# A change to a kernel

A Trainium2 kernel in Tile for eight cores. Each change is traced through the code before it is run; then its result is given, and at the end why.

## The inputs

From the reference program:

~~~python
kernel_name = 'mk_xattn_ffn_d1_seqx_r4_71cc5c'
~~~

The reference program's inputs, by name, type and shape, before any split over the cores:

~~~text
x: bfloat16 [4, 1024, 256]
ctx_768: bfloat16 [4, 64, 192]
L0_xattn_Wq: bfloat16 [256, 1024]
L0_xattn_Wk: bfloat16 [192, 1024]
L0_xattn_Wv: bfloat16 [192, 1024]
L0_xattn_Wo: bfloat16 [1024, 256]
L0_xattn_bo: bfloat16 [256]
L0_ffn_gate_w: bfloat16 [8, 256]
L0_ffn_gate_b: bfloat16 [8]
L0_ffn_w1: bfloat16 [8, 256, 352]
L0_ffn_b1: bfloat16 [8, 352]
L0_ffn_w3: bfloat16 [8, 256, 352]
L0_ffn_b3: bfloat16 [8, 352]
L0_ffn_w2: bfloat16 [8, 352, 256]
L0_ffn_b2: bfloat16 [8, 256]
L0_ffn_sw1: bfloat16 [256, 352]
L0_ffn_sb1: bfloat16 [352]
L0_ffn_sw3: bfloat16 [256, 352]
L0_ffn_sb3: bfloat16 [352]
L0_ffn_sw2: bfloat16 [352, 256]
L0_ffn_sb2: bfloat16 [256]
~~~

## The kernel

This version passes the check below.

~~~python
import numpy as np
import ml_dtypes
import concourse.bass as bass
import concourse.tile as tile
from concourse import mybir
from concourse.kernels.custom_comms.mesh import tile_mesh_allgather_device
BF = mybir.dt.bfloat16
F32 = mybir.dt.float32
AF = mybir.ActivationFunctionType
OP = mybir.AluOpType
AX = mybir.AxisListType
D = 256
C = 192
NH = 16
NP = 8
E = 8
HE = 352
NT = 4
TOK = 512
NHALF = 2
HT = NT // NHALF
HTOK = HT * 128
NJ = 25
EPS = 1e-5
def input_shard_spec():
    return {
        "x": (("core_a", "core_b"), "hbm", None),
        "ctx_768": (("core_a", "core_b"), None, None),
    }
def _consts():
    k = np.zeros((128, 176), np.float32)
    k[:, :128] = np.eye(128)
    sel_d = k[:, 128:160].reshape(128, 4, 8)
    sel_d = np.zeros((128, 2, 2, 8), np.float32)
    for g in range(2):
        for s in range(2):
            for c in range(2):
                sel_d[64 * c:64 * c + 64, g, s, 4 * g + 2 * s + c] = 1.0
    k[:, 128:160] = sel_d.reshape(128, 32)
    for i in range(2):
        for p in range(NP):
            k[64 * i + p, 160 + p] = 1.0
            k[64 * i + 8 + p, 160 + p] = 1.0
        for q in range(4):
            k[64 * i + q, 168 + q] = 1.0
        k[64 * i + 8:64 * i + 16, 172] = 1.0
    return k.astype(ml_dtypes.bfloat16)
def kernel(tc, ins, outs):
    nc = tc.nc
    cst_d = nc.inline_tensor(_consts(), name="const_k")
    x_d = ins["x"]
    ctx_d = ins["ctx_768"]
    out = outs[0]
    ENG = mybir.EngineType
    with tc.sbuf_pool(name="wts", bufs=1) as wp, \
            tc.sbuf_pool(name="work", bufs=2) as kp, \
            tc.psum_pool(name="psum", bufs=1) as pp:
        def mm_tile(shape, dtype=F32, name="mm"):
            return pp.tile(shape, dtype, name=name, tag="mm", bufs=7)
        def wt(shape, dtype, name):
            return wp.tile(shape, dtype, name=name)
        ldma = nc.sync.dma_start
        adma = nc.scalar.dma_start
        xs = wt([128, NT, D], BF, "xs")
        cst = wt([128, 176], BF, "cst")
        ident = cst[:, 0:128]
        ctxs = wt([64, C], BF, "ctxs")
        wk = wt([128, 2, 1024], BF, "wk")
        wv = wt([128, 2, 1024], BF, "wv")
        wq = wt([128, 2, 1024], BF, "wq")
        wo = wt([128, NP, D], BF, "wo")
        bob = wt([128, D], BF, "bob")
        gbb = wt([128, E], BF, "gbb")
        gw = wt([8, D], BF, "gw")
        br = wt([64, 128], BF, "br")
        b2x = wt([128, D], BF, "b2x")
        w1s = wt([128, 2, NJ * 128], BF, "w1s")
        w3s = wt([128, 2, NJ * 128], BF, "w3s")
        w2s = wt([128, NJ, D], BF, "w2s")
        ktbd = wt([128, NP, 128], BF, "ktbd")
        epst = wt([128, 1], F32, "epst")
        warm = wt([128, 512], BF, "warm")
        ctxT = wt([128, 2, 64], BF, "ctxT")
        nm = wt([128, NT, 2, 64], BF, "nm")
        rw = wt([128, NT, 2, 64], BF, "rw")
        sel_d = wt([128, 4, 8, 8], BF, "sel_d")
        sel_r = wt([128, NP, 64], BF, "sel_r")
        sel_w = wt([128, 4, 128], BF, "sel_w")
        lom = wt([128, 1], F32, "lom")
        ebase = wt([128, 16], F32, "ebase")
        nhalf = wt([128, 2], F32, "nhalf")
        gT = wt([128, 2, E], BF, "gT")
        bT = wt([128, 64], F32, "bT")
        vT = wt([128, NP, 64], BF, "vT")
        bmat = wt([128, 2, 2, 2, D], BF, "bmat")
        xf = wt([128, NT, D], F32, "x1")
        H2 = range(NHALF)
        xnT = [wt([128, 2, HTOK], BF, "xnT%d" % h) for h in H2]
        xn2T = [wt([128, 2, HTOK], BF, "xn2T%d" % h) for h in H2]
        xloT = [wt([128, 2, HTOK], BF, "xloT%d" % h) for h in H2]
        qT = [wt([128, NP, HTOK], BF, "qT%d" % h) for h in H2]
        mT = [wt([128, HTOK], BF, "mT%d" % h) for h in H2]
        PT = [wt([128, 2, 2, 2, HTOK], BF, "PT%d" % h) for h in H2]
        PN = [wt([128, 2, 2, 2, HTOK], BF, "PN%d" % h) for h in H2]
        rT = [wt([128, HTOK], BF, "rT%d" % h) for h in H2]
        rwT = [wt([128, HTOK], BF, "rwT%d" % h) for h in H2]
        rwB = [wt([128, E, HTOK], BF, "rwB%d" % h) for h in H2]
        every = wp.tile([128, 8, NT * D], BF, name="every")
        mine = wp.tile([128, NT * D], BF, name="mine")
        vcopy = nc.vector.tensor_copy
        acopy = nc.scalar.copy
        xv = x_d[0].rearrange("(p t) d -> p t d", t=NT)
        ldma(out=xs[:, 0:2, :], in_=xv[:, 0:2, :])
        def loads():
            ldma(out=wk[:, 0, :], in_=ins["L0_xattn_Wk"][0:128, :])
            ldma(out=wk[0:64, 1, :], in_=ins["L0_xattn_Wk"][128:192, :])
            ldma(out=xs[:, 2:4, :], in_=xv[:, 2:4, :])
            ldma(out=wq[:], in_=ins["L0_xattn_Wq"].rearrange("(k p) h -> p k h", p=128))
            ldma(out=wv[:, 0, :], in_=ins["L0_xattn_Wv"][0:128, :])
            ldma(out=wv[0:64, 1, :], in_=ins["L0_xattn_Wv"][128:192, :])
            ldma(out=bob[:], in_=ins["L0_xattn_bo"][None, :].to_broadcast([128, D]))
            ldma(out=wo[:], in_=ins["L0_xattn_Wo"].rearrange("(k p) h -> p k h", p=128))
            ldma(out=gbb[:], in_=ins["L0_ffn_gate_b"][None, :].to_broadcast([128, E]))
            ldma(out=gw[:], in_=ins["L0_ffn_gate_w"][:, :])
            ldma(out=w3s[:, :, 2816:3168], in_=ins["L0_ffn_sw3"].rearrange("(k p) h -> p k h", p=128))
            ldma(out=w1s[:, :, 2816:3168], in_=ins["L0_ffn_sw1"].rearrange("(k p) h -> p k h", p=128))
            ldma(out=w2s[:, 22:24, :], in_=ins["L0_ffn_sw2"][0:256, :].rearrange("(k p) h -> p k h", p=128))
            ldma(out=w2s[0:96, 24, :], in_=ins["L0_ffn_sw2"][256:352, :])
            ldma(out=br[0:22, :], in_=ins["L0_ffn_b1"][:, :].flatten().rearrange("(t p) -> t p", p=128))
            ldma(out=br[22:24, :], in_=ins["L0_ffn_sb1"][0:256].rearrange("(t p) -> t p", p=128))
            ldma(out=br[24:25, 0:96], in_=ins["L0_ffn_sb1"][256:352][None, :])
            ldma(out=br[25:47, :], in_=ins["L0_ffn_b3"][:, :].flatten().rearrange("(t p) -> t p", p=128))
            ldma(out=br[47:49, :], in_=ins["L0_ffn_sb3"][0:256].rearrange("(t p) -> t p", p=128))
            ldma(out=br[49:50, 0:96], in_=ins["L0_ffn_sb3"][256:352][None, :])
            w2f = ins["L0_ffn_w2"][:, :, :].rearrange("e h d -> (e h) d").rearrange("(t p) d -> p t d", p=128)
            for e in range(E):
                for (src, dst) in (("L0_ffn_w3", w3s), ("L0_ffn_w1", w1s)):
                    ldma(out=dst[:, :, e * HE:(e + 1) * HE],
                         in_=ins[src][e].rearrange("(k p) h -> p k h", p=128))
                if e % 2 == 1:
                    lo, hi = [(0, 6), (6, 11), (11, 17), (17, 22)][e // 2]
                    ldma(out=w2s[:, lo:hi, :], in_=w2f[:, lo:hi, :])
                if e == 1:
                    for i in range(2):
                        ldma(out=b2x[64 * i:64 * i + 4, :], in_=ins["L0_ffn_b2"][4 * i:4 * i + 4, :])
                    ldma(out=b2x[4:5, :], in_=ins["L0_ffn_sb2"][None, :])
        def transpose(out_ap, in_ap, n):
            nc.tensor.transpose(out_ap, in_ap, ident[0:n, 0:n])
        def warmup(n):
            for _ in range(n):
                pw = mm_tile([128, 512], F32, "pw")
                nc.tensor.matmul(pw[:], lhsT=warm[:, 0:128], rhs=warm[:], start=True, stop=True)
        def proj(w, name):
            ps = mm_tile([128, NP, 64], F32, name)
            for p in range(NP):
                for k in range(2):
                    nc.tensor.matmul(ps[:, p, :], lhsT=w[:, k, p * 128:(p + 1) * 128], rhs=ctxT[:, k, :], start=(k == 0), stop=(k == 1))
            return ps
        class LN:
            def __init__(self, src, name):
                self.src, self.name = src, name
                self.st = kp.tile([128, HT, 6], F32, name=name + "_st")
                self.mv = kp.tile([128, HT, 2], F32, name=name + "_mv")
                self.rs = kp.tile([128, HT], F32, name=name + "_rs")
            def stats(self, t):
                nc.vector.bn_stats(self.st[:, t, :], self.src(t))
            def aggr(self):
                for t in range(HT):
                    nc.vector.bn_aggr(self.mv[:, t, :], self.st[:, t, :])
            def rstd_act(self):
                lv = kp.tile([128, HT], F32, name=self.name + "_lv")
                nc.scalar.activation(lv[:], self.mv[:, :, 1], AF.Ln, bias=epst[:, 0:1])
                nc.scalar.activation(self.rs[:], lv[:], AF.Exp, scale=-0.5)
            def rstd_pool(self):
                ve = kp.tile([128, HT], F32, name=self.name + "_ve")
                nc.vector.tensor_scalar_add(ve[:], self.mv[:, :, 1], EPS)
                nc.gpsimd.tensor_tensor(self.rs[:], ve[:], nhalf[:], OP.pow)
            def norm(self, eng, dst, t):
                eng.tensor_scalar(dst, self.src(t), self.mv[:, t, 0:1], self.rs[:, t:t + 1], OP.subtract, OP.mult)
        def tr(ph, src, t):
            for k in range(2):
                transpose(ph[:, k, t * 128:(t + 1) * 128], src[:, t, k * 128:(k + 1) * 128], 128)
        def q_proj(hf, engs):
            for q in range(4):
                ps = mm_tile([128, 2, HTOK], F32, "psq")
                for i in range(2):
                    p = 2 * q + i
                    for k in range(2):
                        nc.tensor.matmul(ps[:, i, :], lhsT=wq[:, k, p * 128:(p + 1) * 128], rhs=xnT[hf][:, k, :], start=(k == 0), stop=(k == 1))
                engs[q](qT[hf][:, 2 * q:2 * q + 2, :], ps[:])
        def s_max(hf):
            for g in range(2):
                for t in range(HT):
                    ps = mm_tile([128, 4, 2, 64], F32, "pss")
                    for j in range(4):
                        p = 4 * g + j
                        nc.tensor.matmul(ps[:, j], lhsT=qT[hf][:, p, t * 128:(t + 1) * 128], rhs=ktbd[:, p, :], start=True, stop=True)
                    nc.vector.tensor_reduce(nm[:, hf * HT + t, :, 4 * g:4 * g + 4], ps[:].rearrange("p j i k -> p i j k"), AX.X, OP.max, negate=True)
        def m_t(hf):
            pm = mm_tile([128, HTOK], BF, "pm")
            for t in range(HT):
                transpose(pm[:, t * 128:(t + 1) * 128], nm[:, hf * HT + t].rearrange("p i j -> p (i j)"), 128)
            vcopy(mT[hf][:], pm[:])
        def s_t(hf, g):
            ps = [mm_tile([128, 2, HTOK], F32, "pst%d" % i) for i in range(2)]
            for s in range(2):
                for kind in range(2):
                    for c in range(2):
                        for i in range(2):
                            p = 4 * g + 2 * s + c
                            r = slice(64 * i, 64 * i + 64)
                            o = ps[i][64 * c:64 * c + 64, s, :]
                            if kind == 0:
                                nc.tensor.matmul(o, lhsT=sel_r[r, p, :], rhs=mT[hf][r, :], start=True, stop=False)
                            else:
                                nc.tensor.matmul(o, lhsT=ktbd[r, p, r], rhs=qT[hf][r, p, :], start=False, stop=True)
            for i in range(2):
                nc.scalar.activation(PT[hf][:, g, i], ps[i][:], AF.Exp, scale=0.125)
        def den(hf):
            pd = mm_tile([128, HTOK], F32, "pd")
            n = 0
            for g in range(2):
                for s in range(2):
                    for i in range(2):
                        nc.tensor.matmul(pd[64 * i:64 * i + 64, :], lhsT=sel_d[:, 2 * g + s].rearrange("p a b -> p (a b)"), rhs=PT[hf][:, g, i, s, :], start=(n == 0), stop=(n == 3))
                    n += 1
            ld = kp.tile([128, HTOK], F32, name="ld")
            nc.scalar.activation(ld[:], pd[:], AF.Ln)
            r32 = kp.tile([128, HTOK], F32, name="r32")
            nc.scalar.activation(r32[:], ld[:], AF.Exp, scale=-1.0)
            return r32
        def r_split(hf, r32):
            hi = kp.tile([128, HTOK], BF, name="rhi")
            nc.vector.tensor_scalar_mul(hi[:], r32[:], lom[:, 0:1])
            nc.vector.tensor_tensor(rT[hf][:], r32[:], hi[:], OP.subtract)
        def bcast(hf, g):
            ps = [mm_tile([128, 2, HTOK], F32, "psr%d" % i) for i in range(2)]
            for s in range(2):
                for c in range(2):
                    for i in range(2):
                        p = 4 * g + 2 * s + c
                        r = slice(64 * i, 64 * i + 64)
                        nc.tensor.matmul(ps[i][64 * c:64 * c + 64, s, :], lhsT=sel_r[r, p, :], rhs=rT[hf][r, :], start=True, stop=True)
            return ps
        def pn(hf, g, i, ps):
            nc.vector.tensor_tensor(PN[hf][:, g, i], PT[hf][:, g, i], ps[i][:], OP.mult)
        def prep_b(g, engs):
            ps = [mm_tile([128, 2, D], F32, "psb%d" % i) for i in range(2)]
            for s in range(2):
                for c in range(2):
                    for i in range(2):
                        p = 4 * g + 2 * s + c
                        r = slice(64 * i, 64 * i + 64)
                        nc.tensor.matmul(ps[i][64 * c:64 * c + 64, s, :], lhsT=vT[r, p, :], rhs=wo[r, p, :], start=True, stop=True)
            for i in range(2):
                engs[i](bmat[:, g, i], ps[i][:])
        def y_out(hf, t):
            py = mm_tile([128, D], F32, "py")
            n = 0
            for g in range(2):
                for i in range(2):
                    for s in range(2):
                        nc.tensor.matmul(py[:], lhsT=PN[hf][:, g, i, s, t * 128:(t + 1) * 128], rhs=bmat[:, g, i, s, :], start=(n == 0), stop=(n == 7))
                        n += 1
            return py
        def x1_add(hf, t, py):
            nc.vector.tensor_tensor(xf[:, hf * HT + t, :], py[:], xf[:, hf * HT + t, :], OP.add)
        def logits(hf):
            pr = mm_tile([128, HT, E], F32, "pr")
            for t in range(HT):
                for n, (src, k) in enumerate([(xn2T, 0), (xn2T, 1), (xloT, 0), (xloT, 1)]):
                    nc.tensor.matmul(pr[:, t, :], lhsT=src[hf][:, k, t * 128:(t + 1) * 128], rhs=gT[:, k, :], start=(n == 0), stop=(n == 3))
            return pr
        def softmax_in(pr):
            mx = kp.tile([128, HT], F32, name="mx")
            nc.vector.tensor_reduce(mx[:], pr[:], AX.X, OP.max)
            lg = kp.tile([128, HT, E], F32, name="lg")
            nc.vector.tensor_tensor(lg[:], pr[:], mx[:].unsqueeze(2).to_broadcast([128, HT, E]), OP.subtract)
            return lg
        def exp_act(lg):
            ex = kp.tile([128, HT, E], F32, name="ex")
            nc.scalar.activation(ex[:], lg[:], AF.Exp)
            return ex
        def exp_pool(lg):
            ex = kp.tile([128, HT, E], F32, name="ex")
            nc.gpsimd.tensor_tensor(ex[:], ebase[:].rearrange("p (t e) -> p t e", t=HT), lg[:], OP.pow)
            return ex
        def top2(hf, ex):
            sm = kp.tile([128, HT], F32, name="sm")
            nc.vector.reduce_sum(sm[:], ex[:], AX.X)
            ri = kp.tile([128, HT], F32, name="ri")
            nc.vector.reciprocal(ri[:], sm[:])
            sc = kp.tile([128, HT, E], F32, name="sc")
            nc.vector.tensor_tensor(sc[:], ex[:], ri[:].unsqueeze(2).to_broadcast([128, HT, E]), OP.mult)
            bi = kp.tile([128, HT, E], F32, name="bi")
            nc.vector.tensor_tensor(bi[:], sc[:], gbb[:].unsqueeze(1).to_broadcast([128, HT, E]), OP.add)
            m8 = kp.tile([128, HT, 8], F32, name="m8")
            for t in range(HT):
                nc.vector.max(m8[:, t, :], bi[:, t, :])
            for t in range(HT):
                nc.vector.scalar_tensor_tensor(
                    rw[:, hf * HT + t, :, 0:4], bi[:, t, :].rearrange("p (i q) -> p i q", i=2), m8[:, t, 1:2],
                    sc[:, t, :].rearrange("p (i q) -> p i q", i=2), OP.is_ge, OP.mult)
        def rw_t(hf):
            prw = mm_tile([128, HTOK], BF, "prw")
            for t in range(HT):
                transpose(prw[:, t * 128:(t + 1) * 128], rw[:, hf * HT + t].rearrange("p i j -> p (i j)"), 128)
            vcopy(rwT[hf][:], prw[:])
        def rw_b(hf, r2, engs):
            ps = [mm_tile([128, 2, HTOK], F32, "psw%d" % i) for i in range(2)]
            for z in range(2):
                for i in range(2):
                    r = slice(64 * i, 64 * i + 64)
                    nc.tensor.matmul(ps[i][:, z, :], lhsT=sel_w[r, 2 * r2 + z, :], rhs=rwT[hf][r, :], start=True, stop=True)
            for i in range(2):
                e0 = 4 * i + 2 * r2
                engs[i](rwB[hf][:, e0:e0 + 2, :], ps[i][:])
        def hsize(j):
            return 96 if j == 24 else 128
        def ffn_mm(hf, j):
            m, c0 = hsize(j), j * 128
            ab = mm_tile([128, 2, HTOK], F32, "ab")
            for i, w in ((1, w3s), (0, w1s)):
                for k in range(2):
                    nc.tensor.matmul(ab[0:m, i, :], lhsT=w[:, k, c0:c0 + m], rhs=xn2T[hf][:, k, :], start=(k == 0), stop=(k == 1))
            return ab
        def ffn_u(j, ab):
            m = hsize(j)
            u = kp.tile([128, HTOK], BF, name="u", bufs=4)
            nc.scalar.activation(u[0:m], ab[0:m, 1, :], AF.Identity, bias=bT[0:m, 25 + j:26 + j])
            return u
        def ffn_v(j, ab, u):
            m = hsize(j)
            v = kp.tile([128, HTOK], BF, name="v", bufs=6)
            nc.vector.scalar_tensor_tensor(v[0:m], ab[0:m, 0, :], bT[0:m, j:j + 1], u[0:m], OP.add, OP.mult)
            return v
        def ffn_s(j, v):
            m = hsize(j)
            s = kp.tile([128, HTOK], BF, name="s", bufs=14)
            nc.scalar.activation(s[0:m], v[0:m], AF.Silu)
            return s
        acc = {}
        def ffn_w(hf, j, s):
            if j >= 22:
                return s
            c0 = j * 128
            w_ = kp.tile([128, HTOK], BF, name="w", bufs=3)
            p0 = 0
            while p0 < 128:
                e = (c0 + p0) // HE
                p1 = min(128, (e + 1) * HE - c0, 64 if p0 == 32 else 128)
                nc.vector.tensor_tensor(w_[p0:p1], s[p0:p1], rwB[hf][p0:p1, e, :], OP.mult)
                p0 = p1
            return w_
        def ffn_down(hf, j, w_, first, last):
            m = hsize(j)
            if first:
                acc[hf] = pp.tile([128, HT, D], F32, name="py2", tag="acc", bufs=1)
            py = acc[hf]
            for t in range(HT):
                nc.tensor.matmul(py[:, t, :], lhsT=w_[0:m, t * 128:(t + 1) * 128], rhs=w2s[0:m, j, :], start=first and t == 0, stop=last and t == HT - 1, skip_group_check=True)
        def ffn_bias(hf):
            for t in range(HT):
                nc.tensor.matmul(acc[hf][:, t, :], lhsT=rwT[hf][:, t * 128:(t + 1) * 128], rhs=b2x[:], start=False, stop=False, skip_group_check=True)
        def finish(hf):
            h = slice(hf * HT, hf * HT + HT)
            nc.vector.tensor_tensor(mine[:, hf * HT * D:(hf + 1) * HT * D].rearrange("p (t d) -> p t d", t=HT), acc[hf][:], xf[:, h, :], OP.add)
        with tc.manual_schedule(engines={ENG.PE, ENG.Activation, ENG.DVE, ENG.Pool}):
            nc.vector.memset(warm[:], 0.0)
            nc.scalar.preload_act_table_set("natural_log_exp_and_others")
            adma(out=cst[:], in_=cst_d[:, :])
            adma(out=ctxs[:], in_=ctx_d[0])
            nc.vector.memset(epst[:], EPS)
            nc.vector.memset(ctxT[64:128, 1, :], 0.0)
            nc.vector.memset(wk[64:128, 1, :], 0.0)
            nc.gpsimd.memset(ktbd[:], 0.0)
            nc.gpsimd.memset(wv[64:128, 1, :], 0.0)
            nc.gpsimd.memset(br[:], 0.0)
            nc.gpsimd.memset(b2x[:], 0.0)
            nc.gpsimd.memset(nm[:], 0.0)
            nc.gpsimd.memset(rw[:], 0.0)
            nc.gpsimd.memset(rw[:, :, 0, 4:5], 1.0)
            nc.gpsimd.memset(ebase[:], float(np.e))
            nc.gpsimd.memset(nhalf[:], -0.5)
            loads()
            gcopy = nc.gpsimd.tensor_copy
            gcopy(sel_r[:], cst[:, 160:168].unsqueeze(2).to_broadcast([128, NP, 64]))
            gcopy(sel_d[:], cst[:, 128:160].rearrange("p (a j) -> p a j", a=4).unsqueeze(2).to_broadcast([128, 4, 8, 8]))
            gcopy(lom[:], cst[:, 172:173])
            gcopy(sel_w[:], cst[:, 168:172].unsqueeze(2).to_broadcast([128, 4, 128]))
            for hf in H2:
                h = slice(hf * HT, hf * HT + HT)
                nc.gpsimd.tensor_tensor(xf[:, h, :], xs[:, h, :], bob[:].unsqueeze(1).to_broadcast([128, HT, D]), OP.add)
            warmup(7)
            l0 = LN(lambda t: xs[:, t, :], "ln1")
            l1 = LN(lambda t: xs[:, HT + t, :], "ln1b")
            xn0 = kp.tile([128, HT, D], BF, name="xn")
            xn1 = kp.tile([128, HT, D], BF, name="xn")
            l0.stats(0)
            l0.stats(1)
            l0.aggr()
            l0.rstd_act()
            pt = mm_tile([128, 2, 64], BF, "ptc")
            transpose(pt[:, 0, :], ctxs[:, 0:128], 64)
            transpose(pt[0:64, 1, :], ctxs[:, 128:192], 64)
            vcopy(ctxT[:, 0, :], pt[:, 0, :])
            vcopy(ctxT[0:64, 1, :], pt[0:64, 1, :])
            l0.norm(nc.vector, xn0[:, 0, :], 0)
            l0.norm(nc.vector, xn0[:, 1, :], 1)
            warmup(2)
            px = mm_tile([128, 2, HTOK], BF, "px")
            tr(px, xn0, 0)
            tr(px, xn0, 1)
            l1.stats(0)
            vcopy(xnT[0][:], px[:])
            l1.stats(1)
            l1.aggr()
            l1.rstd_act()
            psk = proj(wk, "psk")
            acopy(ktbd[0:64, :, 0:64], psk[0:64, :, :])
            vcopy(ktbd[64:128, :, 64:128], psk[64:128, :, :])
            q_proj(0, [acopy, vcopy, acopy, acopy])
            l1.norm(nc.vector, xn1[:, 0, :], 0)
            l1.norm(nc.vector, xn1[:, 1, :], 1)
            px = mm_tile([128, 2, HTOK], BF, "px")
            tr(px, xn1, 0)
            tr(px, xn1, 1)
            vcopy(xnT[1][:], px[:])
            s_max(0)
            q_proj(1, [acopy] * 4)
            psv = proj(wv, "psv")
            acopy(vT[:], psv[:])
            m_t(0)
            s_t(0, 0)
            s_max_t = None
            s_t(0, 1)
            s_max(1)
            r0 = den(0)
            prep_b(0, [acopy, vcopy])
            m_t(1)
            r_split(0, r0)
            s_t(1, 0)
            b00 = bcast(0, 0)
            b01 = bcast(0, 1)
            for i in range(2):
                pn(0, 0, i, b00)
            s_t(1, 1)
            prep_b(1, [acopy, acopy])
            for i in range(2):
                pn(0, 1, i, b01)
            pg = mm_tile([128, 2, E], BF, "pg")
            for k in range(2):
                transpose(pg[:, k, :], gw[:, k * 128:(k + 1) * 128], 8)
            acopy(gT[:], pg[:])
            pb = mm_tile([128, 64], BF, "pb")
            transpose(pb[:], br[:], 64)
            acopy(bT[:], pb[:])
            r1 = den(1)
            y0 = y_out(0, 0)
            r_split(1, r1)
            b10 = bcast(1, 0)
            pn(1, 0, 0, b10)
            m0 = LN(lambda t: xf[:, t, :], "ln2")
            x1_add(0, 0, y0)
            m0.stats(0)
            y1 = y_out(0, 1)
            pn(1, 0, 1, b10)
            x1_add(0, 1, y1)
            m0.stats(1)
            m0.aggr()
            m0.rstd_act()
            b11 = bcast(1, 1)
            pn(1, 1, 0, b11)
            hi0 = kp.tile([128, HT, D], BF, name="xhi")
            lo0 = kp.tile([128, HT, D], BF, name="xlo")
            xz0 = kp.tile([128, HT, D], F32, name="xn2")
            for t in range(HT):
                m0.norm(nc.vector, hi0[:, t, :], t)
            pn(1, 1, 1, b11)
            for t in range(HT):
                m0.norm(nc.vector, xz0[:, t, :], t)
            nc.gpsimd.tensor_tensor(lo0[:, 0, :], xz0[:, 0, :], hi0[:, 0, :], OP.subtract)
            ph = mm_tile([128, 2, HTOK], BF, "ph")
            tr(ph, hi0, 0)
            tr(ph, hi0, 1)
            acopy(xn2T[0][:], ph[:])
            nc.vector.tensor_tensor(lo0[:, 1, :], xz0[:, 1, :], hi0[:, 1, :], OP.subtract)
            y2 = y_out(1, 0)
            y3 = y_out(1, 1)
            x1_add(1, 0, y2)
            pl = mm_tile([128, 2, HTOK], BF, "pl")
            tr(pl, lo0, 0)
            tr(pl, lo0, 1)
            vcopy(xloT[0][:], pl[:])
            x1_add(1, 1, y3)
            order = [(0, j) for j in [22, 23, 24] + list(range(22))] + [(1, j) for j in list(range(22)) + [22, 23, 24]]
            N = len(order)
            st = [dict() for _ in range(N)]
            def a_stage(n):
                hf, j = order[n]
                st[n]["ab"] = ffn_mm(hf, j)
                st[n]["u"] = ffn_u(j, st[n]["ab"])
            def v_stage(n):
                hf, j = order[n]
                st[n]["v"] = ffn_v(j, st[n]["ab"], st[n]["u"])
            def s_stage(n):
                st[n]["s"] = ffn_s(order[n][1], st[n]["v"])
            def w_stage(n):
                hf, j = order[n]
                st[n]["w"] = ffn_w(hf, j, st[n]["s"])
            def d_stage(n):
                hf, j = order[n]
                k = n % 25
                ffn_down(hf, j, st[n]["w"], k == 0, k == 24)
                if k == 20:
                    ffn_bias(hf)
                if k == 24:
                    finish(hf)
            a_stage(0)
            pr0 = logits(0)
            a_stage(1)
            lg0 = softmax_in(pr0)
            ex0 = exp_act(lg0)
            m1 = LN(lambda t: xf[:, HT + t, :], "ln2")
            v_stage(0)
            v_stage(1)
            s_stage(0)
            top2(0, ex0)
            a_stage(2)
            s_stage(1)
            v_stage(2)
            m1.stats(0)
            a_stage(3)
            s_stage(2)
            rw_t(0)
            w_stage(0)
            d_stage(0)
            v_stage(3)
            m1.stats(1)
            m1.aggr()
            m1.rstd_pool()
            rw_b(0, 0, [acopy, vcopy])
            a_stage(4)
            s_stage(3)
            w_stage(1)
            d_stage(1)
            v_stage(4)
            hi1 = kp.tile([128, HT, D], BF, name="xhi")
            lo1 = kp.tile([128, HT, D], BF, name="xlo")
            xz1 = kp.tile([128, HT, D], F32, name="xn2")
            for t in range(HT):
                m1.norm(nc.gpsimd, xz1[:, t, :], t)
                nc.gpsimd.tensor_copy(hi1[:, t, :], xz1[:, t, :])
            for t in range(HT):
                nc.gpsimd.tensor_tensor(lo1[:, t, :], xz1[:, t, :], hi1[:, t, :], OP.subtract)
            a_stage(5)
            rw_b(0, 1, [acopy, vcopy])
            s_stage(4)
            w_stage(2)
            d_stage(2)
            v_stage(5)
            nd = 3
            hold = {}
            def extra(n):
                if n == 10:
                    p = mm_tile([128, 2, HTOK], BF, "ph")
                    tr(p, hi1, 0)
                    tr(p, hi1, 1)
                    vcopy(xn2T[1][:], p[:])
                elif n == 12:
                    p = mm_tile([128, 2, HTOK], BF, "pl")
                    tr(p, lo1, 0)
                    tr(p, lo1, 1)
                    vcopy(xloT[1][:], p[:])
                elif n == 13:
                    hold["pr"] = logits(1)
                elif n == 14:
                    hold["ex"] = exp_pool(softmax_in(hold["pr"]))
                elif n == 19:
                    top2(1, hold["ex"])
                elif n == 20:
                    rw_t(1)
                elif n == 21:
                    rw_b(1, 0, [acopy, vcopy])
                elif n == 22:
                    rw_b(1, 1, [acopy, vcopy])
            nw = nd
            for n in range(6, N + 5):
                if n < N:
                    a_stage(n)
                if n - 1 < N:
                    s_stage(n - 1)
                dl = 4 if n < N else 3
                while nd <= min(n - dl, nw - 1, N - 1):
                    d_stage(nd)
                    nd += 1
                wl = 3 if n < N else 2
                while nw <= min(n - wl, N - 1):
                    w_stage(nw)
                    nw += 1
                if n < N:
                    v_stage(n)
                extra(n)
            while nd < N:
                d_stage(nd)
                nd += 1
        tile_mesh_allgather_device(tc, every[:], mine[:], "R p f -> S p R f", replica_groups=[list(range(8))])
        of = out[:, :, :].rearrange("b s d -> (b s) d").rearrange("(r p t) d -> p r (t d)", r=8, p=128)
        for g in range(4):
            nc.sync.dma_start(out=of[:, 2 * g:2 * g + 2, :], in_=every[:, 2 * g:2 * g + 2, :])
~~~

## The check

Each version is built for the chip and then run in the instruction-level simulator with its race detector on. The run must end, and the outputs must be finite and agree with the reference within bounds. A version can fail by a data race, a semaphore race, a deadlock, NaN or inf, wrong values, a read of memory that it has not written, or a refusal by the build. The simulator fills memory that was never written with NaN and refuses most reads of bytes that still belong to an earlier tile. Tile gives a tile its slot at its first write; tiles of one tag take their slots in the order in which the code first writes them, while other ready work may be reordered; a deadlock over slots is found when the kernel is built. The race detector takes semaphore waits and drains, with what follows from them, as order. Queue order serves between TensorE's matmuls and transposes, except in the row-tile case below; on another engine it does not order a compute instruction's write after an earlier compute instruction's read, whatever the distance. It also counts as data races, when nothing orders them, two engines on one PSUM bank and 32-partition quadrant, reads included; two matmuls from different row tiles of one tiling mode into one bank and quadrant; and two Pool instructions in which different Q7 cores both read or both write the same 16 partitions, the cores being counted from each operand's start partition. A wait on an engine's compute instruction covers its earlier compute instructions. Most reads of SBUF or PSUM bytes last written under another tensor's name are refused, padding included.

## Change 1, to the kernel above

~~~diff
--- before.py
+++ after.py
@@ -3,7 +3,7 @@
 import concourse.bass as bass
 import concourse.tile as tile
 from concourse import mybir
-from concourse.kernels.custom_comms.mesh import tile_mesh_allgather_device
+from concourse.libnrt import get_dma_mask_from_physical, logical_to_physical_core_id, PhysicalAddress
 BF = mybir.dt.bfloat16
 F32 = mybir.dt.float32
 AF = mybir.ActivationFunctionType
@@ -22,6 +22,7 @@
 HTOK = HT * 128
 NJ = 25
 EPS = 1e-5
+NARM = 128
 def input_shard_spec():
     return {
         "x": (("core_a", "core_b"), "hbm", None),
@@ -365,7 +366,28 @@
         def finish(hf):
             h = slice(hf * HT, hf * HT + HT)
             nc.vector.tensor_tensor(mine[:, hf * HT * D:(hf + 1) * HT * D].rearrange("p (t d) -> p t d", t=HT), acc[hf][:], xf[:, h, :], OP.add)
-        with tc.manual_schedule(engines={ENG.PE, ENG.Activation, ENG.DVE, ENG.Pool}):
+        of = out[:, :, :].rearrange("b s d -> (b s) d").rearrange("(r p t) d -> p r (t d)", r=8, p=128)
+        def gather(hf):
+            cols = slice(hf * HT * D, (hf + 1) * HT * D)
+            for arm in tc.SwitchCoreId(engines=[ENG.Pool, ENG.SP], n=NARM):
+                rank = arm.logical % 8
+                base = arm.logical - rank
+                dst = PhysicalAddress.from_phys(logical_to_physical_core_id(base, arm.node_id_4), node_id=arm.node_id_4)
+                if rank:
+                    cc.remote_dma(every[:, rank, cols], mine[:, cols], remote_sem=cc.sems[hf],
+                                  pid=dst.pnc, routing_id=dst.rid,
+                                  dma_engine_mask=get_dma_mask_from_physical(arm.pa.phys, dst.phys))
+                else:
+                    cc.wait_entry_barrier(synchronizes=[])
+                    total = 0
+                    for r in range(1, 8):
+                        src = logical_to_physical_core_id(base + r, arm.node_id_4)
+                        total += get_dma_mask_from_physical(src, dst.phys).bit_count()
+                    cc.wait_inc(cc.sems[hf], total, acquire=[every[:, :, cols]])
+                    nc.sync.dma_start(out=of[:, 0, cols], in_=mine[:, cols])
+                    nc.sync.dma_start(out=of[:, 1:8, cols], in_=every[:, 1:8, cols])
+        with tc.collective(replica_groups=[list(range(8))], shared_outs=[every[:]], sems=2) as cc, \
+                tc.manual_schedule(engines={ENG.PE, ENG.Activation, ENG.DVE, ENG.Pool}):
             nc.vector.memset(warm[:], 0.0)
             nc.scalar.preload_act_table_set("natural_log_exp_and_others")
             adma(out=cst[:], in_=cst_d[:, :])
@@ -516,6 +538,7 @@
                     ffn_bias(hf)
                 if k == 24:
                     finish(hf)
+                    gather(hf)
             a_stage(0)
             pr0 = logits(0)
             a_stage(1)
@@ -604,7 +627,3 @@
             while nd < N:
                 d_stage(nd)
                 nd += 1
-        tile_mesh_allgather_device(tc, every[:], mine[:], "R p f -> S p R f", replica_groups=[list(range(8))])
-        of = out[:, :, :].rearrange("b s d -> (b s) d").rearrange("(r p t) d -> p r (t d)", r=8, p=128)
-        for g in range(4):
-            nc.sync.dma_start(out=of[:, 2 * g:2 * g + 2, :], in_=every[:, 2 * g:2 * g + 2, :])
~~~

### Trace

1. The hunks, in order.
 a. The import of `tile_mesh_allgather_device` goes. `get_dma_mask_from_physical`, `logical_to_physical_core_id` and `PhysicalAddress` come in.
 b. `NARM = 128` is the number of arms of a switch on core id.
 c. `of` moves above the schedule, and `gather(hf)` is added. It touches `every`, `mine`, `cc.sems[hf]`, `out`, and the Pool and SP queues.
 d. `tc.collective(..., shared_outs=[every[:]], sems=2)` now encloses the manual schedule.
 e. `gather(hf)` is called after `finish(hf)`.
 f. The all-gather and its four output DMAs at the end are removed.
 No PSUM bank, pool tag or tile shape changes.

2. When does `gather` run? `order` has N = 50 entries. `d_stage(n)` computes `k = n % 25`, so k is 24 at n = 24 and n = 49. `finish(0)` and `gather(0)` are traced at d_stage 24, and `finish(1)` and `gather(1)` at d_stage 49. Inside the main loop `nd <= n - 4` admits nd = 24 at n = 28 at the earliest, while later stages still run. `gather(1)` falls in the tail, where the lag shrinks to 3. Each half is gathered exactly once.

3. Which bytes are sent? `cols = slice(hf * HT * D, (hf + 1) * HT * D)` gives 0:512 for half 0 and 512:1024 for half 1. `finish(hf)` writes `mine[:, hf*512:(hf+1)*512]` on DVE, and `gather` reads the same columns under the same tensor name. The read of `mine[:, cols]` therefore depends on the DVE write, and Tile's tracking supplies the wait. Could `finish(1)` overwrite what the half 0 DMA still reads? Its columns are 512 to 1023 and the DMA reads 0 to 511, so they are disjoint. Nothing else writes `mine`.

4. Do senders collide at the destination? For logical id 3, rank is 3, base is 0, and the write goes to `every[:, 3, 0:512]` on core 0. For id 7 it is `every[:, 7, 0:512]`. For id 13, rank is 5 and base is 8. Ranks 1 to 7 hit seven disjoint blocks, and the two halves differ in columns. No two writers share bytes. `every` is a single `wp` tile of 16 KiB per partition, named in `shared_outs`, and is allocated identically by one program on all cores.

5. Does the receiver read unwritten bytes? Rank 0 reads `every[:, 1:8, cols]`, exactly the blocks that ranks 1 to 7 send. Block 0 is never sent, and it is not read: `of[:, 0, cols]` comes from `mine[:, cols]`. The acquire names `every[:, :, cols]`, wider than the read, but it claims arrival rather than reading block 0. The read of block 0 by the old final DMAs is gone with hunk f.

6. Can the wait pass early? Each sender passes `dma_engine_mask=get_dma_mask_from_physical(arm.pa.phys, dst.phys)`. The receiver sums `.bit_count()` of the same function over r = 1..7 with the same destination. If each masked engine posts one increment, the total equals all increments of the half. The Trainium skill's DMA engine page says that each participating engine's last descriptor is a strongly ordered +1, landing after that engine's data, and that only the full count means everything has landed. That page describes local DMAs, and the printed lines do not show how `remote_dma` counts. The summed wait fits that form. A partial total cannot satisfy it, because every sender's full share is required.

7. Can half 1's increments satisfy half 0's wait? Half 0 uses `cc.sems[0]` and half 1 uses `cc.sems[1]`, which matches `sems=2`. Each semaphore has one wait on rank 0, so a fast rank's second DMA cannot fill a slow rank's first. This closes the in-flight-sharing hazard that the same page warns of.

8. Can a sender write before rank 0 is ready? Only the rank 0 arm calls `cc.wait_entry_barrier(synchronizes=[])`. Senders have no printed wait of that name. The collective declares `every` as a shared output and `remote_dma` is a method of `cc`, so the ready wait may sit inside it, but that line is not printed. On rank 0, nothing local writes or reads `every` before the acquire, so an early arrival would overwrite no live data.

9. Does rank 0's repeated barrier wait hang? It is called once in each half. Whether the second call is satisfied by the same count is not printed. The first is met when peers signal entry, and no peer's entry depends on rank 0's output.

10. Is there a cycle? In `gather(0)`, rank 0's Pool or SP may block until seven peers send half 0. Each peer sends after its own `finish(0)`, which uses only local data. No peer waits for rank 0 to finish. Locally, Pool's last compute is `exp_pool` at n = 14 (`hold["ex"] = exp_pool(...)`), well before n = 28, so a blocked Pool starves neither PE, ACT nor DVE. SP's other work is the first `xs` load and `loads()`, traced long before, needing only the gpsimd memsets of `br` and `b2x`. The blocked switch delays nothing that half 1 needs.

11. Is the PSUM accumulator affected? `acc` has `bufs=1`. The half 1 tile is first written at d_stage 25, after `finish(0)` has read the half 0 tile on DVE. `gather` touches no PSUM, so that order is unchanged.

12. Are the operands legal? `remote_dma` and `dma_start` move bf16 between SBUF and SBUF or DRAM with 128 partitions outermost. `of[:, 0, cols]` is [128, 512] against `mine[:, cols]` [128, 512]. `of[:, 1:8, cols]` is [128, 7, 512] against the same shape of `every`. No cast appears that the old output DMA lacked. There are no transposing DMAs (all transposes are on TensorE), so the hang that the Trainium skill's hang debugging page lists for crossbar transposes beside remote writes does not arise.

13. Is `out` complete? Rank 0 writes blocks 0 and 1 to 8 in both halves: 8 × 1024 columns, all of `of`. The row map `(r p t) d` is as before. Ranks 1 to 7 write nothing to `out`, whereas earlier every core wrote it all. If the check reads `out` on each core, those bytes are unwritten NaN; if it reads the first core of the group, nothing is missing. The line that picks the core is not printed. The deliberate `base` as sole destination is consistent with a single read copy but does not prove it.

14. Weighing. Bytes, columns, semaphore totals and waits agree. The riskiest new access is rank 0's read of `every[:, 1:8, cols]`, closed by `cc.wait_inc(cc.sems[hf], total, acquire=[every[:, :, cols]])`. What remains open is the unwritten `out` on seven cores and the unseen barrier code. The forecast is a pass, with NaN in the outputs of ranks 1 to 7 as the leading alternative.

Verdict before the run: it passes the check (chance of passing: 66 in 100).

### Result

The version passed the check.

## Why change 1 passed

A near version read memory that it had not written, or went out of bounds:

~~~text
concourse.bass_interp.WorkerFailure: Worker process crashed during simulation: 3 (exit code 1), 4 (exit code 1), 7 (exit code 1)
Worker 3 raised RuntimeError: Attempt to read data for sbuf tensor every_155 (id: 58) accessed memory that's uninitialized
(The other workers' errors are in this exception's `raised`, and on stderr.)
~~~

From that version to this one:

~~~diff
--- before.py
+++ after.py
@@ -370,5 +370,5 @@
         def gather(hf):
             cols = slice(hf * HT * D, (hf + 1) * HT * D)
-            for arm in tc.SwitchCoreId(engines=[ENG.Pool], n=NARM):
+            for arm in tc.SwitchCoreId(engines=[ENG.Pool, ENG.SP], n=NARM):
                 rank = arm.logical % 8
                 base = arm.logical - rank
@@ -385,6 +385,6 @@
                         total += get_dma_mask_from_physical(src, dst.phys).bit_count()
                     cc.wait_inc(cc.sems[hf], total, acquire=[every[:, :, cols]])
-            nc.sync.dma_start(out=of[:, 1:8, cols], in_=every[:, 1:8, cols])
-            nc.sync.dma_start(out=of[:, 0, cols], in_=mine[:, cols])
+                    nc.sync.dma_start(out=of[:, 0, cols], in_=mine[:, cols])
+                    nc.sync.dma_start(out=of[:, 1:8, cols], in_=every[:, 1:8, cols])
         with tc.collective(replica_groups=[list(range(8))], shared_outs=[every[:]], sems=2) as cc, \
                 tc.manual_schedule(engines={ENG.PE, ENG.Activation, ENG.DVE, ENG.Pool}):
~~~

The riskiest access is the read `in_=every[:, 1:8, cols]`. Every send has `base` as its destination, so only the core of rank 0 ever receives blocks 1 to 7 of `every`. On the other seven cores nothing writes them.

Two things keep the read right. Both output DMAs stand inside the `else:` arm, so only rank 0 issues them, and the switch lists `ENG.SP`, the engine that `nc.sync.dma_start` uses. On rank 0, `cc.wait_inc(cc.sems[hf], total, acquire=[every[:, :, cols]])` makes the later read wait for the count of all seven senders. The call itself holds no engine. Each half has its own semaphore and its own 512 columns.

The near version put both DMAs after the switch, and its switch listed only `ENG.Pool`. All eight cores then read `every[:, 1:8, cols]`. A read after the join waits for the largest count over the arms, but the join pads the other arms up to it, so no data stands behind the count there. The message fits: worker 3 read uninitialized memory of `every_155`, and workers 4 and 7 crashed too. The message names no instruction, but this output DMA is the only line of the code that reads `every`. The rules on `acquire` and padding are settled facts of the tools; the uninitialized read comes from the message.

On a chip. No chip run of this version is shown, and a pass in the simulator leaves that open.

The trace in hindsight. Steps 5 and 6 decided it: rank 0 reads only blocks that were sent, after the full count. The trace never said that a read outside the arm would meet unwritten bytes on the other cores; step 13 only noted that they write no output.

Step 13 is false in "blocks 0 and 1 to 8": `1:8` is blocks 1 to 7, eight blocks with block 0.

Step 10 guessed that Pool may block until the peers send; `cc.wait_inc` holds no engine, and the later read waits. Steps 6, 8 and 9 rested on unprinted `remote_dma` and barrier code. The pass settles for the checker that the second barrier call does not hang and that `out` unwritten on ranks 1 to 7 is accepted.

To carry over. When an all-gather becomes a gather to one rank, check that every read of the receive buffer stands in that rank's arm, with its issuing engine in the switch; a padded count after the join does not mean that data arrived on the other cores.
